# A change to a kernel

A Trainium2 kernel in raw Bass. Each change is traced through the code before it is run; then its result is given, and at the end why.

## The inputs

The reference program's inputs, by name, type and shape:

~~~text
L0_attn_x: float32 [2, 1024, 512]
L0_attn_Wq: float32 [512, 512]
L0_attn_bq: float32 [512]
L0_attn_Wk: float32 [512, 16]
L0_attn_bk: float32 [16]
L0_attn_Wv: float32 [512, 16]
L0_attn_bv: float32 [16]
L0_attn_Wo: float32 [512, 512]
L0_attn_bo: float32 [512]
L0_ffn_w_gate_up: float32 [2752, 512]
L0_ffn_w_down: float32 [512, 1376]
L1_attn_Wq: float32 [512, 512]
L1_attn_Wk: float32 [512, 128]
L1_attn_Wv: float32 [512, 128]
L1_attn_Wo: float32 [512, 512]
L1_ffn_W_base: float32 [512, 512]
L1_ffn_b_base: float32 [512]
L1_ffn_W_router: float32 [8, 512]
L1_ffn_lora_A: float32 [8, 16, 512]
L1_ffn_lora_B: float32 [8, 512, 16]
~~~

## The kernel

This version passes the check below. Parts that the changes do not touch are left out, as marked.

~~~python
from contextlib import ExitStack
import concourse.bass as bass
from concourse import mybir
ALU = mybir.AluOpType
ACT = mybir.ActivationFunctionType
BF16 = mybir.dt.bfloat16
F32 = mybir.dt.float32
F32R = mybir.dt.float32r
U32 = mybir.dt.uint32
AX_X = mybir.AxisListType.X
P = 128
B, N, D = 2, 1024, 512
T = B * N
TT = T // P
KC = D // P
CH = 512
NCH = T // CH
H, DH = 32, 16
HG = 4
NG = H // HG
KT = N // P
QC = N // CH
TPC = CH // P
F = 1376
FT = -(-F // P)
E, R = 8, 16
W_SLOTS = 3
ROUNDS = [list(range(j, min(j + W_SLOTS, FT))) for j in range(0, FT, W_SLOTS)]
EPS = 1e-5
SCALE = 1.0 / DH ** 0.5
MASKED = -1e30
SLOTS = 4
ITERS = B * NG // SLOTS
SP_RING, PQ = 3, 2
P_RING = PQ * HG
BURST_AT = 2
MID_LAG = 2
PARTS = 3
ROWS = 6 * DH
MROWS = 2
XN_RING = [8, TT]
NX = TPC * HG
XI = NX + 1
MAX_END = [0.98, 0.95]
TAIL = [11, 0]
def width_f(j):
    return min(P, F - j * P)
def main_items(causal, qc):
    kts = TPC * (qc + 1) if causal else KT
    return [(kt, h, max(0, kt - TPC * qc) * P if causal else 0) for kt in range(kts) for h in range(HG)]
def weight_views(t, j):
    w = width_f(j)
    gu = KC * 2 * P
    return (t[:, 0:gu].rearrange("p (q c) -> p q c", c=P)[:, :, 0:w], t[0:w, gu:gu + D])
def max_items():
    r = [[(c, qt, h) for qt in range(TPC) for h in range(HG)] for c in range(QC)]
    return r[0] + r[1][:2] + [(0, None, None)] + r[1][2:] + [(1, None, None)]
def max_width(causal, qc, qt):
    return (TPC * qc + qt + 1) * P if causal else N
def build(nc, x, wq0, bq0, wk0, bk0, wv0, bv0, wo0, bo0, wgu, wdn, wq1, wk1, wv1, wo1,
          wbase, bbase, wrt, la, lb, rcos, rsin, out):
    ctx = ExitStack()
    with ctx:
        def sb(name, shape, dt=F32):
            return ctx.enter_context(nc.sbuf_tensor(name, shape, dt))
        def sem(name):
            return ctx.enter_context(nc.semaphore(name))
        qparts = [nc.dram_tensor(f"qparts{l}", [B * H, PARTS * DH, N], BF16, kind="Internal").ap() for l in (0, 1)]
        kparts = [nc.dram_tensor(f"kparts{l}", [B * kv, PARTS * DH, N], BF16, kind="Internal").ap()
                  for l, kv in ((0, 1), (1, NG))]
        numer = [nc.dram_tensor(f"numer{l}", [B * H, DH, N], F32, kind="Internal").ap() for l in (0, 1)]
        inverse = [nc.dram_tensor(f"inverse{l}", [B * H, N], F32, kind="Internal").ap() for l in (0, 1)]
        denom = [nc.dram_tensor(f"denom{l}", [B * H, N], F32, kind="Internal").ap() for l in (0, 1)]
        acc = sb("acc", [P, TT, D])
        xnT = sb("xnT", [P, KC, T])
        w_q = sb("w_q", [P, KC, D])
        w_kv = sb("w_kv", [P, KC, 256])
        w_o = sb("w_o", [P, KC, D])
        bias_q = sb("bias_q", [P, KC])
        bias_kv = sb("bias_kv", [2 * DH, 1])
        bias_o = sb("bias_o", [P, D])
        v_all = sb("v_all", [P, B * NG, KT, DH + 1])
        ident = sb("ident", [P, P])
        identb = sb("identb", [P, P], BF16)
        mask_kq = sb("mask_kq", [P, P], BF16)
        mask_qk = sb("mask_qk", [P, P], BF16)
        iota8u = sb("iota8u", [P, E], U32)
        iota8 = sb("iota8", [P, E])
        stats = sb("stats", [P, TT, 6])
        mv = sb("mv", [P, TT, 2])
        var = sb("var", [P, TT])
        std = sb("std", [P, TT])
        rstd = sb("rstd", [P, TT])
        nwt = sb("nwt", [P, TT])
        with ExitStack() as own:
            def fb(name, shape, dt=F32):
                return own.enter_context(nc.sbuf_tensor(name, shape, dt))
            GU = KC * 2 * P
# ... lines 99 to 111 left out
        AR = 25 * 1024
        arena = sb("arena", [P, AR])
        used = [0]
        def region(cols, dt=F32, parts=P):
            a = used[0]
            used[0] += cols
            assert used[0] <= AR, used[0]
            v = arena[0:parts, a:a + cols]
            return v if dt == F32 else v.bitcast(dt)
        used[0] = W_SLOTS * (GU + D)
# ... lines 122 to 140 left out
        NQ = KC + 1
        used[0] = 0
        q32 = [region(CH) for _ in range(NQ)]
        rest = [region(CH) for _ in range(NQ)]
        part = [region(PARTS * CH // 2, BF16).rearrange("p (s q) -> p s q", s=PARTS) for _ in range(NQ)]
        rope_cos = region(N)
        rope_sin = region(N)
        projection_end = used[0]
        used[0] = 0
        prob = [region(CH) for _ in range(P_RING)]
        o_sb = [region(CH) for _ in range(QC)]
        inv = [region(H * N // P) for _ in range(B)]
        den = [[], [region(N) for _ in range(KC)]]
        den[0].append(region(N))
        assert used[0] <= projection_end
        used[0] = projection_end
        den[0] += [region(N) for _ in range(KC - 1)]
        res = [den[0][i][:, 0:D] for i in range(4)]
        q_slot = [region(HG * N // 2, BF16).rearrange("p (c h q) -> p c h q", c=QC, h=HG) for _ in range(SLOTS)]
        k_slot = [region(N // 2, BF16) for _ in range(SLOTS)]
        v_slot = [region(KT * (DH + 1)).rearrange("p (k d) -> p k d", k=KT) for _ in range(SLOTS)]
        maxes = [region(NX) for _ in range(QC)]
        negm = [region(MROWS * P // 2, BF16).rearrange("p (s q) -> p s q", s=MROWS) for _ in range(QC)]
        ps = ctx.enter_context(nc.psum_tensor("ps", [P, 8 * CH], F32))
        def bank(i, n=1):
            return ps[:, i * CH:(i + n) * CH]
        def sems(l):
            names = (
                     "eps_done sqrt_done xn_ready xn_T xnT_ready acc_biased q_ready q32_ready hi_done rest_ready "
                     "mid_done lo_done v_ready v_done v_slot_ready s_ready p_ready pv_done o_copied x_ready "
                     "x_done mhi_done m_ready inv_ready on_ready0 on_ready1 y2_ready y2_evac wo_hi_done "
                     "wo_ready xo_hi_done xo_ready ").split()
# ... lines 173 to 176 left out
            S = {n: sem(f"{n}_{l}") for n in names}
            S["q_out"] = [sem(f"q_out{m}_{l}") for m in range(NQ)]
            S["slot_in"] = [sem(f"slot_in{u}_{l}") for u in range(SLOTS)]
            S["m_in"] = [sem(f"m_in{c}_{l}") for c in range(QC)]
            S["o_out"] = [sem(f"o_out{c}_{l}") for c in range(QC)]
# ... lines 182 to 189 left out
        L = [sems(0), sems(1)]
# ... lines 191 to 198 left out
        KVW = [DH, NG * DH]
        V_STEPS = [NCH, TT]
        per_group = [sum(len(main_items(l == 1, c)) for c in range(QC)) for l in (0, 1)]
        group_quads = [n // HG for n in per_group]
        block = ctx.enter_context(nc.Block())
        @block.sync
        def _(sp):
# ... lines 206 to 208 left out
            def load_projections(l):
                S = L[l]
# ... lines 211 to 222 left out
            def load_ffn0(js):
                S = L[0]
                for j in js:
                    w = width_f(j)
                    raw = w_raw[:, j % 2, :]
                    gu = raw[:, 0:GU].rearrange("p (k g c) -> p k g c", k=KC, g=2)
                    if j >= 2:
                        sp.wait_ge(S["w_ready"], j - 1)
                    for g in range(2):
                        sp.dma_start(gu[:, :, g, 0:w], wgu[:, g * F + j * P:g * F + j * P + w].rearrange("(k p) n -> p k n", p=P)).then_inc(S["raw_in"][j % 2], 16)
                    sp.dma_start(raw[0:w, GU:GU + D], wdn[j * P:j * P + w, :]).then_inc(S["raw_in"][j % 2], 16)
            def load_ffn1():
                S = L[1]
                r = "(k p) n -> p k n"
                sp.dma_start(w_base, wbase.rearrange(r, p=P)).then_inc(S["wf_in"], 16)
                sp.dma_start(w_ar[:, :, 0:E * R], la.rearrange(r, p=P)).then_inc(S["wf_in"], 16)
                sp.dma_start(w_ar[:, :, E * R:E * R + E], wrt.rearrange(r, p=P)).then_inc(S["wf_in"], 16)
                sp.dma_start(w_lb, lb).then_inc(S["wf_in"], 16)
            def store_parts(l, b):
                S = L[l]
                with sp.Fori(0, QC) as cc:
                    for m in range(NQ):
                        sp.wait_ge(S["lo_done"], (b * QC + cc) * NQ + m + 1)
                        for s in range(PARTS):
                            rows = slice(s * DH, (s + 1) * DH)
                            if m < KC:
                                h0 = b * H + m * (P // DH)
                                dst, src = qparts[l][h0:h0 + P // DH, rows, bass.ts(cc, CH)], part[m][:, s, :]
                            elif l == 0:
                                dst, src = kparts[l][b:b + 1, rows, bass.ts(cc, CH)], part[m][0:DH, s, :]
                            else:
                                dst, src = kparts[l][b * NG:(b + 1) * NG, rows, bass.ts(cc, CH)], part[m][:, s, :]
                            sp.dma_start(dst, src).then_inc(S["q_out"][m], 16)
            def load_slot(l, it, u):
                S = L[l]
                n = it * SLOTS + u
                q = qparts[l][n * HG:(n + 1) * HG, :, :]
                kn = n if l else it // (ITERS // B)
                k = kparts[l][kn:kn + 1, :, :]
                for row, rows in ((0, 3 * DH), (3 * DH, 2 * DH), (5 * DH, DH)):
                    for c in range(QC):
                        sp.dma_start(q_slot[u][row:row + rows, c, :, :],
                                     q[:, 0:rows, c * CH:(c + 1) * CH].rearrange("h r q -> r h q")).then_inc(S["slot_in"][u], 16)
                for row, s in ((0, 0), (1, 0), (2, 0), (3, 1), (4, 1), (5, 2)):
                    sp.dma_start(k_slot[u][row * DH:(row + 1) * DH, :],
                                 k[:, s * DH:(s + 1) * DH, :].rearrange("o d q -> (o d) q")).then_inc(S["slot_in"][u], 16)
            def max_rows(l, u, c, m):
                S = L[l]
                sp.wait_ge(S["m_ready"], m + 1)
                for s in range(MROWS):
                    sp.dma_start(q_slot[u][ROWS + s:ROWS + s + 1, c, :, :].rearrange("o h (t q) -> o (h t) q", q=P),
                                 negm[c][0:NX, s, :]).then_inc(S["m_in"][c], 16)
            def store_o(l, it, u, c):
                S = L[l]
                n = it * SLOTS + u
                sp.wait_ge(S["o_copied"], n * QC + c + 2)
                for h in range(HG):
                    sp.dma_start(numer[l][n * HG + h:n * HG + h + 1, :, c * CH:(c + 1) * CH].rearrange("o d q -> (o d) q"),
                                 o_sb[c][32 * h:32 * h + DH, :]).then_inc(S["o_out"][c], 16)
                sp.dma_start(denom[l][n * HG:(n + 1) * HG, c * CH:(c + 1) * CH],
                             o_sb[c][DH:P:32, :]).then_inc(S["o_out"][c], 16)
            def attention(l):
                S = L[l]
                store_parts(l, 0)
                for m in range(NQ):
                    sp.wait_ge(S["q_out"][m], 16 * PARTS * QC)
                load_slot(l, 0, 0)
                store_parts(l, 1)
                for u in range(1, SLOTS - 1):
                    load_slot(l, 0, u)
                for m in range(NQ):
                    sp.wait_ge(S["q_out"][m], 16 * PARTS * NCH)
                for c in range(1 if TAIL[l] else QC):
                    max_rows(l, 0, c, c)
                def step(it, u, last):
                    n = it * SLOTS + u
                    final = last and u == SLOTS - 1
                    if not (last and u > 0):
                        v = (u + SLOTS - 1) % SLOTS
                        sp.wait_ge(S["pv_done"], n * group_quads[l] + PQ)
                        load_slot(l, it if u == 0 else it + 1, v)
                    if TAIL[l]:
                        max_rows(l, u, 1, n * QC + 1)
                        store_o(l, it, u, 0)
                    if not final:
                        max_rows(l, (u + 1) % SLOTS, 0, (n + 1) * QC)
                    if not TAIL[l]:
                        store_o(l, it, u, 0)
                        if not final:
                            max_rows(l, (u + 1) % SLOTS, 1, (n + 1) * QC + 1)
                    store_o(l, it, u, 1)
                for it in range(ITERS - 1):
                    for u in range(SLOTS):
                        step(it, u, False)
                for u in range(SLOTS):
                    if u == 0:
                        load_output(l, 0)
                    if u == 2:
                        load_inverses(l, 0)
                    step(ITERS - 1, u, True)
                load_output(l, 1)
                load_inverses(l, 1)
                if l == 0:
                    sp.wait_ge(S["acc_biased"], TT)
                    sp.dma_start(bias_o[:, :], bbase.partition_broadcast(P)).then_inc(bias_in[1], 16)
            def load_output(l, b):
                S = L[l]
                for c in range(QC):
                    sp.wait_ge(S["o_out"][c], 80 * NG * (b + 1) + 16)
                heads = slice(b * H, (b + 1) * H)
                sp.dma_start(inv[b], denom[l][heads, :].rearrange("h (a n) -> (h a) n", n=H * N // P)).then_inc(S["den_in"][b], 16)
                for t in range(KC):
                    h0 = b * H + t * (P // DH)
                    sp.dma_start(xnT[:, t, b * N:(b + 1) * N],
                                 numer[l][h0:h0 + P // DH, :, :].rearrange("h d q -> (h d) q")).then_inc(S["num_in"][b * KC + t], 16)
            def load_inverses(l, b):
                S = L[l]
                heads = slice(b * H, (b + 1) * H)
                sp.wait_ge(S["inv_ready"], b + 1)
                sp.dma_start(inverse[l][heads, :].rearrange("h (a n) -> (h a) n", n=H * N // P), inv[b]).then_inc(S["inv_out"][b], 16)
                sp.wait_ge(S["inv_out"][b], 16)
                for t in range(KC):
                    h0 = b * H + t * (P // DH)
                    src = inverse[l][h0:h0 + P // DH, :].rearrange("h (o n) -> h o n", o=1).to_broadcast([P // DH, DH, N])
                    sp.dma_start(den[b][t], src).then_inc(S["num_in"][b * KC + t], 16)
            load_ffn0(range(0, 2))
            load_projections(0)
            load_ffn0(range(2, FT))
            for l in (0, 1):
                S = L[l]
# ... lines 353 to 362 left out
            S = L[1]
# ... lines 364 to 369 left out
        def _(pool):
            pool.memset(ident[:, :], 0.0).then_inc(const_a, 1)
            pool.memset(identb[:, :], 0.0).then_inc(const_a, 1)
            pool.memset(mask_kq[:, :], 0.0).then_inc(const_a, 1)
            pool.memset(mask_qk[:, :], 0.0).then_inc(const_a, 1)
            pool.memset(v_all[:, :, :, DH:DH + 1], 1.0).then_inc(const_a, 1)
            pool.wait_ge(const_a, 5)
            for m in (ident, identb):
                pool.affine_select(out=m[:, :], in_=m[:, :], compare_op=ALU.not_equal, fill=1.0, base=0,
# ... lines 379 to 381 left out
            pool.affine_select(out=mask_qk[:, :], in_=mask_qk[:, :], compare_op=ALU.is_ge, fill=MASKED, base=0,
                               pattern=[[-1, P]], channel_multiplier=1).then_inc(const_b, 1)
            pool.iota(iota8u[:, :], pattern=[[1, E]], base=0, channel_multiplier=0).then_inc(iota_done, 1)
            pool.wait_ge(iota_done, 1)
            pool.tensor_copy(iota8[:, :], iota8u[:, :]).then_inc(iota_done, 1)
            for l in (0, 1):
                S = L[l]
                pool.wait_ge(bias_in[l], 16)
                for t in range(TT):
                    pool.wait_ge(S["xn_ready"], t + 1)
                    pool.tensor_tensor(acc[:, t, :], acc[:, t, :], bias_o[:, :], ALU.add).then_inc(S["acc_biased"], 1)
                for c in range(NCH):
                    for m in range(NQ):
                        rows = DH if (m == KC and l == 0) else P
                        pool.wait_ge(S["mid_done"], c * NQ + m + 1)
                        pool.tensor_tensor(part[m][0:rows, 2, :], rest[m][0:rows, :], part[m][0:rows, 1, :],
                                           ALU.subtract).then_inc(S["lo_done"], 1)
                    if c == 0:
                        pool.wait_ge(S["lo_done"], NQ)
                        for u in range(SLOTS):
                            pool.memset(k_slot[u][ROWS:ROWS + MROWS, :], 1.0).then_inc(S["v_slot_ready"], 1)
                        pool.wait_ge(S["v_slot_ready"], SLOTS)
                pool.wait_ge(S["v_done"], V_STEPS[l])
                def v_stage(it, u):
                    n = it * SLOTS + u
                    vn = n if l else it // (ITERS // B)
                    pool.tensor_copy(v_slot[u], v_all[:, vn, :, :]).then_inc(S["v_slot_ready"], 1)
                pool.wait_ge(S["lo_done"], NCH * NQ)
                for u in range(SLOTS):
                    v_stage(0, u)
                for it in range(1, ITERS):
                    for u in range(SLOTS):
                        pool.wait_ge(S["pv_done"], (it * SLOTS + u - SLOTS + 1) * group_quads[l] + PQ)
                        v_stage(it, u)
                for t in range(KC):
                    pool.wait_ge(S["num_in"][t], 16 * 2)
                    o = xnT[:, t, 0:N]
                    pool.tensor_tensor(o, o, den[0][t], ALU.mult).then_inc(S["on_ready0"], 1)
        @block.scalar
        def _(act):
            for l in (0, 1):
                S = L[l]
                def deviation(l, g):
                    act.wait_ge(L[l]["eps_done"], g + 1)
                    act.activation(std[:, g * TPC:(g + 1) * TPC], var[:, g * TPC:(g + 1) * TPC], ACT.Sqrt).then_inc(L[l]["sqrt_done"], 1)
                def copy_T(g):
                    for t in range(g * TPC, (g + 1) * TPC):
                        act.wait_ge(S["xn_T"], t + 1)
                        act.activation(xnT[:, :, t * P:(t + 1) * P], bank(t % 2).rearrange("p (k q) -> p k q", k=KC), ACT.Copy).then_inc(S["xnT_ready"], 1)
# ... lines 431 to 443 left out
                    def x_high(p, tokens):
                        act.activation(x_hi[:, p, :, :], xnT[:, :, tokens], ACT.Copy).then_inc(S["xhi_done"], 1)
# ... lines 446 to 473 left out
                def middle(i):
                    m = i % NQ
                    rows = DH if (m == KC and l == 0) else P
                    act.wait_ge(S["rest_ready"], i + 1)
                    act.activation(part[m][0:rows, 1, :], rest[m][0:rows, :], ACT.Copy).then_inc(S["mid_done"], 1)
# ... lines 479 to 489 left out
                for t in range(TT if l else 0):
                    b, kt = divmod(t, KT)
                    act.wait_ge(S["v_ready"], t + 1)
                    src = bank(5 + t % 3)[:, 0:KVW[l]].rearrange("p (h d) -> p h d", h=NG)
                    act.activation(v_all[:, b * NG:(b + 1) * NG, kt, 0:DH], src, ACT.Copy).then_inc(S["v_done"], 1)
                    if t in (KT, KT + 2):
                        middle(NCH * NQ - MID_LAG + (t - KT) // 2)
                if l == 0:
                    for i in range(NCH * NQ - MID_LAG, NCH * NQ):
# ... lines 499 to 503 left out
                for c in range(QC):
                    act.sem_inc(S["o_out"][c], 16)
                act.sem_inc(S["p_ready"], SP_RING)
                def attend():
                    local = 0
                    def copy_o(n, c, through):
                        act.wait_ge(S["pv_done"], through + PQ)
                        act.wait_ge(S["o_out"][c], n * 80 + 16)
                        act.activation(o_sb[c], bank(7), ACT.Copy).then_inc(S["o_copied"], 1)
                    before = None
                    for n in range(B * NG):
                        for c in range(QC):
                            for i, (kt, h, q0) in enumerate(items[c]):
                                act.wait_ge(S["s_ready"], local + 1)
                                if h == 0:
                                    act.wait_ge(S["pv_done"], local // HG + 1)
                                act.activation(prob[local % P_RING][:, q0:CH], bank(local % SP_RING)[:, q0:CH],
                                               ACT.Exp, scale=SCALE).then_inc(S["p_ready"], 1)
                                local += 1
                                if i == BURST_AT and before:
                                    copy_o(*before)
                                if n == B * NG - 1 and c == 0 and i >= P_RING and i % 2 == 0 and (i - P_RING) // 2 < KC:
                                    k = (i - P_RING) // 2
                                    act.activation(wo_hi[:, k, :], w_o[:, k, :], ACT.Copy).then_inc(S["wo_hi_done"], 1)
                            before = (n, c, local // HG)
                    copy_o(*before)
                attend()
                for c in range(NCH):
                    if c < QC:
                        act.wait_ge(S["on_ready0"], KC)
                    else:
                        act.wait_ge(S["on_ready1"], KC * (c - QC + 1))
                    if c >= 2:
                        act.wait_ge(S["y2_ready"], (c - 1) * TPC)
                    act.activation(xo_hi[:, c % 2, :, :], xnT[:, :, c * CH:(c + 1) * CH], ACT.Copy).then_inc(S["xo_hi_done"], 1)
                    if l == 0 and c == 2:
                        deviation(1, 0)
        @block.vector
        def _(dve):
            made = [0]
            def chained(ins):
                ins.then_inc(dve_chain, 1)
                made[0] += 1
            def wait_chain():
                dve.wait_ge(dve_chain, made[0])
            def normalise(l, g):
                S = L[l]
# ... lines 551 to 557 left out
                wait_chain()
                dve.tensor_scalar(var[:, q], mv[:, q, 1], EPS, None, ALU.add).then_inc(S["eps_done"], 1)
                dve.wait_ge(S["sqrt_done"], g + 1)
                chained(dve.reciprocal(rstd[:, q], std[:, q]))
# ... lines 562 to 578 left out
            for l in (0, 1):
                S = L[l]
                if l == 0:
                    def x_low(p, tokens, n):
                        dve.wait_ge(S["xhi_done"], n)
                        dve.tensor_tensor(x_lo[:, p, :, :], xnT[:, :, tokens], x_hi[:, p, :, :].bitcast(F32),
                                          ALU.subtract).then_inc(S["xc_ready"], 1)
                    dve.wait_ge(S["xnT_ready"], TT)
                    x_low(0, slice(0, CH), 1)
                    for r, js in enumerate(ROUNDS):
                        for n, j in enumerate(js):
                            dve.wait_ge(S["whi_done"], 2 * (j + 1))
                            last = None
                            for raw, hi, lo in zip(weight_views(w_raw[:, j % 2, :], j), weight_views(w_hi[:, n, :], j),
                                                   weight_views(w_lo[:, n, :], j)):
                                last = dve.tensor_tensor(lo, raw, hi.bitcast(F32), ALU.subtract)
                            last.then_inc(S["w_ready"], 1)
                        with dve.Fori(0, NCH // 2) as i:
                            for half in range(2):
# ... lines 598 to 617 left out
                else:
# ... lines 619 to 632 left out
                    dve.wait_ge(S["egap_done"], 1)
                    dve.tensor_scalar(esum, egap, 1.0, None, ALU.add).then_inc(dve_chain, 1)
                    made[0] += 1
                    dve.wait_ge(dve_chain, made[0])
                    dve.reciprocal(winv, esum).then_inc(dve_chain, 1)
                    made[0] += 1
                    dve.wait_ge(dve_chain, made[0])
                    dve.tensor_scalar(wt1, winv, 2.0, None, ALU.mult).then_inc(dve_chain, 1)
                    made[0] += 1
                    dve.wait_ge(dve_chain, made[0])
# ... lines 643 to 664 left out
                def take_v(c):
                    dve.wait_ge(S["v_ready"], c + 1)
                    src = bank(5 + c % 3)[:, 0:2 * DH * TPC].rearrange("p (t d) -> p t d", t=TPC)
                    k0 = c % QC * TPC
                    dve.tensor_copy(v_all[:, c // QC, k0:k0 + TPC, 0:DH], src[:, :, DH:2 * DH]).then_inc(S["v_done"], 1)
                for c in range(NCH):
                    pos = slice(c % QC * CH, (c % QC + 1) * CH)
# ... lines 672 to 692 left out
                if l == 0:
                    take_v(NCH - 1)
                def maxima(n):
                    for e, (c, qt, h) in enumerate(max_items()):
                        j = n * (QC * XI) + e
                        src = bank(3 + 2 * (e % 2), 2)
                        dve.wait_ge(S["x_ready"], j + 1)
                        if qt is not None:
                            dve.tensor_reduce(maxes[c][:, h * TPC + qt:h * TPC + qt + 1], src[:, 0:max_width(l == 1, c, qt)],
                                              AX_X, ALU.max).then_inc(S["x_done"], 1)
                            continue
                        if not (isinstance(n, int) and n == 0):
                            dve.wait_ge(S["m_in"][c], n * (16 * MROWS))
                        mt = src[0:NX, 0:P]
                        dve.tensor_scalar(negm[c][0:NX, 0, :], mt, -1.0, None, ALU.mult).then_inc(S["mhi_done"], 1)
                        dve.wait_ge(S["mhi_done"], n * QC + c + 1)
                        dve.scalar_tensor_tensor(negm[c][0:NX, 1, :], mt, -1.0, negm[c][0:NX, 0, :], ALU.mult,
                                                 ALU.subtract).then_inc(S["m_ready"], 1)
                        dve.wait_ge(S["m_ready"], n * QC + c + 1)
                        dve.sem_inc(S["x_done"], 1)
                maxima(0)
                def invert(b):
                    dve.wait_ge(S["den_in"][b], 16)
                    dve.reciprocal(inv[b], inv[b]).then_inc(S["inv_ready"], 1)
                for n in range(1, B * NG - 2):
                    maxima(n)
                invert(0)
                maxima(B * NG - 2)
                maxima(B * NG - 1)
                def low(c):
                    dve.wait_ge(S["xo_hi_done"], c + 1)
                    dve.tensor_tensor(xo_lo[:, c % 2, :, :], xnT[:, :, c * CH:(c + 1) * CH], xo_hi[:, c % 2, :, :].bitcast(F32),
                                      ALU.subtract).then_inc(S["xo_ready"], 1)
                dve.wait_ge(S["wo_hi_done"], KC)
                dve.tensor_tensor(wo_lo, w_o[:, :, :], wo_hi.bitcast(F32), ALU.subtract).then_inc(S["wo_ready"], 1)
                low(0)
                invert(1)
                low(1)
                for half in range(QC):
                    for t in range(KC):
                        if half == 0:
                            dve.wait_ge(S["num_in"][KC + t], 16 * 2)
                        o = xnT[:, t, N + half * CH:N + (half + 1) * CH]
                        dve.tensor_tensor(o, o, den[1][t][:, half * CH:(half + 1) * CH], ALU.mult).then_inc(S["on_ready1"], 1)
                for t in range(TT):
                    dve.wait_ge(S["y2_ready"], t + 1)
# ... lines 739 to 752 left out
        def _(pe):
            def passes(out_, hi_w, lo_w, hi_x, lo_x, start, stop):
                pe.matmul(out_, hi_w, hi_x, start=start, stop=False)
                pe.matmul(out_, hi_w, lo_x, start=False, stop=False)
                return pe.matmul(out_, lo_w, hi_x, start=False, stop=stop)
            pe.wait_ge(const_b, 4)
            for l in (0, 1):
                S = L[l]
                if l == 1:
                    pe.wait_ge(L[0]["y2_evac"], 10)
                for t in range(TT):
# ... lines 764 to 766 left out
                    for k in range(KC):
                        last = pe.transpose(bank(t % 2)[:, k * P:(k + 1) * P], xn[l][t % XN_RING[l]][:, k * P:(k + 1) * P], ident[:, :])
                    last.then_inc(S["xn_T"], 1)
                pe.wait_ge(S["xnT_ready"], TT)
                if l == 1:
                    pe.wait_ge(L[0]["y2_evac"], TT)
                if l == 0:
                    pe.sem_inc(S["hid_done"], 1)
                    pe.sem_inc(S["y_evac"], 1)
                    def chunk_of_round(r, js, c, p):
                        base = NCH * W_SLOTS * r + c * len(js)
                        def down(n):
                            w = width_f(js[n])
                            pe.wait_ge(S["hid_done"], base + n + 2)
                            if n == 0:
                                pe.wait_ge(S["y_evac"], TT * r + c * TPC + 1)
                            for t in range(TPC):
                                q = slice(t * P, (t + 1) * P)
                                last = passes(bank(4 + t), h_hi[0:w, n % 2, q], h_lo[0:w, n % 2, q], w_hi[0:w, n, GU:GU + D],
                                              w_lo[0:w, n, GU:GU + D], n == 0, n == len(js) - 1)
                                if n == len(js) - 1:
                                    last.then_inc(S["y_ready"], 1)
                        pe.wait_ge(S["xc_ready"], NCH * r + c + 1)
                        for n, j in enumerate(js):
# ... lines 791 to 793 left out
                            for g in range(2):
                                for k in range(KC):
                                    f0 = (2 * k + g) * P
                                    last = passes(bank(2 * g + n % 2)[0:w, :], w_hi[:, n, f0:f0 + w], w_lo[:, n, f0:f0 + w],
                                                  x_hi[:, p, k, :], x_lo[:, p, k, :], k == 0, k == KC - 1)
                            last.then_inc(S["gu_ready"], 1)
                            if n >= 1:
                                down(n - 1)
# ... lines 802 to 806 left out
                else:
                    pe.wait_ge(S["wf_in"], 16 * 4)
                    for t in range(TT):
                        if t >= 2:
                            pe.wait_ge(S["hl_sb"], t - 1)
                        for k in range(KC):
                            last = pe.matmul(bank(t % 2)[:, 0:E * R + E], xnT[:, k, t * P:(t + 1) * P], w_ar[:, k, :],
                                             start=(k == 0), stop=(k == KC - 1))
                        last.then_inc(S["hl_ready"], 1)
                    pe.wait_ge(S["hl_sb"], TT)
                    def base_product(t):
                        if t >= 6:
                            pe.wait_ge(S["b_evac"], t - 5)
                        for k in range(KC):
                            pe.matmul(bank(2 + t % 6), xnT[:, k, t * P:(t + 1) * P], w_base[:, k, :], start=(k == 0), stop=False)
                    def lora_product(t):
                        pe.wait_ge(S["hwT_sb"], t + 1)
                        pe.matmul(bank(2 + t % 6), hwT[:, t, :], w_lb, start=False, stop=True).then_inc(S["b_ready"], 1)
                    for t in range(6):
                        base_product(t)
# ... lines 827 to 837 left out
                if l == 0:
                    pe.wait_ge(S["y_evac"], TT * len(ROUNDS) + 1)
                else:
                    pe.wait_ge(S["b_evac"], TT)
                kw = KVW[l]
                def transpose_v(c):
                    pe.wait_ge(S["q32_ready"], (c + 1) * NQ)
                    if c >= 3:
                        pe.wait_ge(S["v_done"], c - 2)
                    for t in range(TPC):
                        last = pe.transpose(bank(5 + c % 3)[:, 2 * DH * t:2 * DH * (t + 1)], q32[KC][0:2 * DH, t * P:(t + 1) * P],
                                            ident[0:2 * DH, 0:2 * DH])
                    last.then_inc(S["v_ready"], 1)
                for c in range(NCH):
                    if c:
                        pe.wait_ge(S["q32_ready"], c * NQ)
                    for m in range(NQ):
                        for k in range(KC):
                            wide = P if m < KC or l else 2 * kw
                            w = w_q[:, k, m * P:(m + 1) * P] if m < KC else w_kv[:, k, 0:wide]
                            last = pe.matmul(bank(m)[0:wide, :], w, xnT[:, k, c * CH:(c + 1) * CH],
                                             start=(k == 0), stop=(k == KC - 1))
                        last.then_inc(S["q_ready"], 1)
                        if l == 0 and c and m == 0:
                            transpose_v(c - 1)
                if l == 0:
                    transpose_v(NCH - 1)
                for t in range(TT if l else 0):
                    if t >= 3:
                        pe.wait_ge(S["v_done"], t - 2)
                    for k in range(KC):
                        last = pe.matmul(bank(5 + t % 3)[:, 0:kw], xnT[:, k, t * P:(t + 1) * P], w_kv[:, k, kw:2 * kw],
                                         start=(k == 0), stop=(k == KC - 1))
                    last.then_inc(S["v_ready"], 1)
                pe.wait_ge(S["v_done"], V_STEPS[l])
                pe.wait_ge(S["q32_ready"], NCH * NQ)
# ... lines 874 to 876 left out
                pe.sem_inc(S["o_copied"], 1)
                pe.sem_inc(S["pv_done"], PQ)
                XL = max_items()
                def max_pieces():
                    r = []
                    for e, (c, qt, h) in enumerate(XL):
                        w = 1 if qt is None else max_width(causal, c, qt)
                        r += [(e, k0, min(w, k0 + CH), w) for k0 in range(0, w, CH)]
                    return r
                XP = max_pieces()
# ... lines 887 to 889 left out
                def pace(pieces):
                    cost = [400 if XL[e][1] is None else w + 100 for e, k0, k1, w in pieces]
                    starts, cum = [], 0
                    for (e, k0, k1, w), c in zip(pieces, cost):
                        starts.append(cum)
                        cum += c if k1 == w else 0
                    return [a * MAX_END[l] * group_items / cum for a in starts]
                steps = pace(tail + head)
                def max_piece(n, u, piece):
                    e, k0, k1, w = piece
                    c, qt, h = XL[e]
                    dst = bank(3 + 2 * (e % 2), 2)
                    j = n * len(XL) + e
                    if k0 == 0 and not (isinstance(j, int) and j < 2):
                        pe.wait_ge(S["x_done"], j - 1 if e < len(XL) - 1 else j)
                    if qt is None:
                        pe.transpose(dst[0:NX, 0:P], maxes[c], ident[:, :]).then_inc(S["x_ready"], 1)
                        return
                    diag = causal and k1 == w
                    last = pe.matmul(dst[:, k0:k1], q_slot[u][0:ROWS, c, h, qt * P:(qt + 1) * P], k_slot[u][0:ROWS, k0:k1],
                                     start=True, stop=not diag)
                    if diag:
                        last = pe.matmul(dst[:, w - P:w], identb[:, :], mask_qk[:, :], start=False, stop=True)
                    if k1 == w:
                        last.then_inc(S["x_ready"], 1)
                def attend():
                    pending = []
                    local = 0
                    def pv_quad():
                        quad = [pending.pop(0) for _ in range(HG)]
                        pe.wait_ge(S["p_ready"], quad[-1][0] + 1 + SP_RING)
                        for idx, n, c, kt, h, q0, nkt in quad:
                            if kt == 0 and h == 0:
                                pe.wait_ge(S["o_copied"], n * QC + c + 1)
                            mm = pe.matmul(bank(7)[32 * h:32 * h + DH + 1, q0:CH], v_slot[n % SLOTS][:, kt, :], prob[idx % P_RING][:, q0:CH],
                                           start=(kt == 0), stop=(kt == nkt - 1), tile_position=(0, 32 * h))
                        mm.then_inc(S["pv_done"], 1)
                    for n in range(B * NG):
                        u = n % SLOTS
                        has_next = n < B * NG - 1
                        pe.wait_ge(S["v_slot_ready"], n + 1 + SLOTS)
                        done = 0
                        i_g = 0
                        for c in range(QC):
                            nkt = len(items[c]) // HG
                            for i, (kt, h, q0) in enumerate(items[c]):
                                if i == 0:
                                    pe.wait_ge(S["m_in"][c], (n + 1) * (16 * MROWS))
                                slot = local % SP_RING
                                pe.wait_ge(S["p_ready"], local + 1)
                                diag = causal and kt >= TPC * c
                                mm = pe.matmul(bank(slot)[:, q0:CH], k_slot[u][0:ROWS + MROWS, kt * P:(kt + 1) * P],
                                               q_slot[u][0:ROWS + MROWS, c, h, q0:CH], start=True, stop=not diag)
                                if diag:
                                    mm = pe.matmul(bank(slot)[:, q0:q0 + P], identb[:, :], mask_kq[:, :], start=False, stop=True)
                                mm.then_inc(S["s_ready"], 1)
                                pending.append((local, n, c, kt, h, q0, nkt))
                                local += 1
                                i_g += 1
                                while done < len(tail + head if has_next else tail) and steps[done] < i_g:
                                    if done < len(tail):
                                        max_piece(n, u, tail[done])
                                    else:
                                        v = (n + 1) % SLOTS
                                        if done == len(tail):
                                            pe.wait_ge(S["slot_in"][v], ((n + 1) // SLOTS + 1) * (16 * 12))
                                        max_piece(n + 1, v, head[done - len(tail)])
                                    done += 1
                                if h == BURST_AT and len(pending) > HG:
                                    pv_quad()
                    while pending:
                        pv_quad()
                pe.wait_ge(S["slot_in"][0], 16 * 12)
                pe.wait_ge(S["v_slot_ready"], SLOTS)
                for piece in head:
                    max_piece(0, 0, piece)
                attend()
                pe.wait_ge(S["o_copied"], B * NG * QC + 1)
                pe.wait_ge(S["wo_ready"], 1)
                for t in range(TT):
                    c, q = t // TPC, slice(t % TPC * P, (t % TPC + 1) * P)
                    pe.wait_ge(S["xo_ready"], c + 1)
                    if t >= 8:
                        pe.wait_ge(S["y2_evac"], t - 7)
                    for k in range(KC):
                        last = passes(bank(t % 8), xo_hi[:, c % 2, k, q], xo_lo[:, c % 2, k, q], wo_hi[:, k, :], wo_lo[:, k, :], k == 0, k == KC - 1)
                    last.then_inc(S["y2_ready"], 1)
def kernel(**inputs):
    import numpy as _np
# ... lines 979 to 981 left out
    def flat(name):
        return _np.ascontiguousarray(inputs[name])
# ... lines 984 to 996 left out
    angle = (_np.arange(N, dtype=_np.float32)[None, :] * _np.tile(_np.repeat(freq, 2), P // DH)[:, None]).astype(_np.float32)
# ... lines 998 to 1002 left out
    for name, a in laid.items():
        arrays[f"in_{name}"] = a
        args.append(nc.dram_tensor(f"in_{name}", a.shape, _mybir.dt.from_np(a.dtype), kind="ExternalInput").ap())
    args.append(nc.dram_tensor("out_0", (T, D), F32, kind="ExternalOutput").ap())
# ... lines 1007 to 1010 left out
~~~

## The check

Each version is built for the chip and then run in the instruction-level simulator with its race detector on. The run must end, and the outputs must be finite and agree with the reference within bounds. A version can fail by a data race, a semaphore race, a deadlock, NaN or inf, wrong values, a read of memory that it has not written, or a refusal by the build. The simulator fills memory that was never written with NaN and refuses most reads of bytes that still belong to an earlier tile.

## Change 1, to the kernel above

~~~diff
--- before.py
+++ after.py
@@ -29,11 +29,12 @@
 EPS = 1e-5
 SCALE = 1.0 / DH ** 0.5
 MASKED = -1e30
-SLOTS = 4
-ITERS = B * NG // SLOTS
-SP_RING, PQ = 3, 2
+SLOTS = 3
+GROUPS = B * NG
+SP_RING, PQ = 3, 4
 P_RING = PQ * HG
 BURST_AT = 2
+BURST = 2
 MID_LAG = 2
 PARTS = 3
 ROWS = 6 * DH
@@ -79,7 +80,7 @@
         bias_q = sb("bias_q", [P, KC])
         bias_kv = sb("bias_kv", [2 * DH, 1])
         bias_o = sb("bias_o", [P, D])
-        v_all = sb("v_all", [P, B * NG, KT, DH + 1])
+        v_all = sb("v_all", [P, GROUPS, KT, DH + 1])
         ident = sb("ident", [P, P])
         identb = sb("identb", [P, P], BF16)
         mask_kq = sb("mask_kq", [P, P], BF16)
@@ -150,14 +151,19 @@
         prob = [region(CH) for _ in range(P_RING)]
         o_sb = [region(CH) for _ in range(QC)]
         inv = [region(H * N // P) for _ in range(B)]
-        den = [[], [region(N) for _ in range(KC)]]
-        den[0].append(region(N))
-        assert used[0] <= projection_end
+        den = [[region(N)], [arena[:, (KC + i) * N:(KC + i + 1) * N] for i in range(KC)]]
+        assert 2 * KC * N <= P_RING * CH and used[0] <= projection_end
         used[0] = projection_end
         den[0] += [region(N) for _ in range(KC - 1)]
         res = [den[0][i][:, 0:D] for i in range(4)]
-        q_slot = [region(HG * N // 2, BF16).rearrange("p (c h q) -> p c h q", c=QC, h=HG) for _ in range(SLOTS)]
-        k_slot = [region(N // 2, BF16) for _ in range(SLOTS)]
+        LAST = (GROUPS - 1) % SLOTS
+        q_slot, k_slot = [None] * SLOTS, [None] * SLOTS
+        slot_order = [u for u in range(SLOTS) if u != LAST]
+        for u in slot_order:
+            q_slot[u] = region(HG * N // 2, BF16).rearrange("p (c h q) -> p c h q", c=QC, h=HG)
+        for u in slot_order + [LAST]:
+            k_slot[u] = region(N // 2, BF16)
+        q_slot[LAST] = region(HG * N // 2, BF16).rearrange("p (c h q) -> p c h q", c=QC, h=HG)
         v_slot = [region(KT * (DH + 1)).rearrange("p (k d) -> p k d", k=KT) for _ in range(SLOTS)]
         maxes = [region(NX) for _ in range(QC)]
         negm = [region(MROWS * P // 2, BF16).rearrange("p (s q) -> p s q", s=MROWS) for _ in range(QC)]
@@ -253,11 +259,11 @@
                             else:
                                 dst, src = kparts[l][b * NG:(b + 1) * NG, rows, bass.ts(cc, CH)], part[m][:, s, :]
                             sp.dma_start(dst, src).then_inc(S["q_out"][m], 16)
-            def load_slot(l, it, u):
-                S = L[l]
-                n = it * SLOTS + u
+            def load_slot(l, n):
+                S = L[l]
+                u = n % SLOTS
                 q = qparts[l][n * HG:(n + 1) * HG, :, :]
-                kn = n if l else it // (ITERS // B)
+                kn = n if l else n // NG
                 k = kparts[l][kn:kn + 1, :, :]
                 for row, rows in ((0, 3 * DH), (3 * DH, 2 * DH), (5 * DH, DH)):
                     for c in range(QC):
@@ -272,9 +278,8 @@
                 for s in range(MROWS):
                     sp.dma_start(q_slot[u][ROWS + s:ROWS + s + 1, c, :, :].rearrange("o h (t q) -> o (h t) q", q=P),
                                  negm[c][0:NX, s, :]).then_inc(S["m_in"][c], 16)
-            def store_o(l, it, u, c):
-                S = L[l]
-                n = it * SLOTS + u
+            def store_o(l, n, c):
+                S = L[l]
                 sp.wait_ge(S["o_copied"], n * QC + c + 2)
                 for h in range(HG):
                     sp.dma_start(numer[l][n * HG + h:n * HG + h + 1, :, c * CH:(c + 1) * CH].rearrange("o d q -> (o d) q"),
@@ -286,40 +291,34 @@
                 store_parts(l, 0)
                 for m in range(NQ):
                     sp.wait_ge(S["q_out"][m], 16 * PARTS * QC)
-                load_slot(l, 0, 0)
+                load_slot(l, 0)
                 store_parts(l, 1)
-                for u in range(1, SLOTS - 1):
-                    load_slot(l, 0, u)
+                for n in range(1, SLOTS - 1):
+                    load_slot(l, n)
                 for m in range(NQ):
                     sp.wait_ge(S["q_out"][m], 16 * PARTS * NCH)
                 for c in range(1 if TAIL[l] else QC):
                     max_rows(l, 0, c, c)
-                def step(it, u, last):
-                    n = it * SLOTS + u
-                    final = last and u == SLOTS - 1
-                    if not (last and u > 0):
-                        v = (u + SLOTS - 1) % SLOTS
+                for n in range(GROUPS):
+                    u, v = n % SLOTS, (n + 1) % SLOTS
+                    if n == GROUPS - 4:
+                        load_output(l, 0)
+                    if n == GROUPS - 2:
+                        load_inverses(l, 0)
+                    final = n == GROUPS - 1
+                    if n + SLOTS - 1 < GROUPS:
                         sp.wait_ge(S["pv_done"], n * group_quads[l] + PQ)
-                        load_slot(l, it if u == 0 else it + 1, v)
+                        load_slot(l, n + SLOTS - 1)
                     if TAIL[l]:
                         max_rows(l, u, 1, n * QC + 1)
-                        store_o(l, it, u, 0)
+                        store_o(l, n, 0)
                     if not final:
-                        max_rows(l, (u + 1) % SLOTS, 0, (n + 1) * QC)
+                        max_rows(l, v, 0, (n + 1) * QC)
                     if not TAIL[l]:
-                        store_o(l, it, u, 0)
+                        store_o(l, n, 0)
                         if not final:
-                            max_rows(l, (u + 1) % SLOTS, 1, (n + 1) * QC + 1)
-                    store_o(l, it, u, 1)
-                for it in range(ITERS - 1):
-                    for u in range(SLOTS):
-                        step(it, u, False)
-                for u in range(SLOTS):
-                    if u == 0:
-                        load_output(l, 0)
-                    if u == 2:
-                        load_inverses(l, 0)
-                    step(ITERS - 1, u, True)
+                            max_rows(l, v, 1, (n + 1) * QC + 1)
+                    store_o(l, n, 1)
                 load_output(l, 1)
                 load_inverses(l, 1)
                 if l == 0:
@@ -402,17 +401,11 @@
                             pool.memset(k_slot[u][ROWS:ROWS + MROWS, :], 1.0).then_inc(S["v_slot_ready"], 1)
                         pool.wait_ge(S["v_slot_ready"], SLOTS)
                 pool.wait_ge(S["v_done"], V_STEPS[l])
-                def v_stage(it, u):
-                    n = it * SLOTS + u
-                    vn = n if l else it // (ITERS // B)
-                    pool.tensor_copy(v_slot[u], v_all[:, vn, :, :]).then_inc(S["v_slot_ready"], 1)
                 pool.wait_ge(S["lo_done"], NCH * NQ)
-                for u in range(SLOTS):
-                    v_stage(0, u)
-                for it in range(1, ITERS):
-                    for u in range(SLOTS):
-                        pool.wait_ge(S["pv_done"], (it * SLOTS + u - SLOTS + 1) * group_quads[l] + PQ)
-                        v_stage(it, u)
+                for n in range(GROUPS):
+                    if n >= SLOTS:
+                        pool.wait_ge(S["pv_done"], (n - SLOTS + 1) * group_quads[l] + PQ)
+                    pool.tensor_copy(v_slot[n % SLOTS], v_all[:, n if l else n // NG, :, :]).then_inc(S["v_slot_ready"], 1)
                 for t in range(KC):
                     pool.wait_ge(S["num_in"][t], 16 * 2)
                     o = xnT[:, t, 0:N]
@@ -511,7 +504,7 @@
                         act.wait_ge(S["o_out"][c], n * 80 + 16)
                         act.activation(o_sb[c], bank(7), ACT.Copy).then_inc(S["o_copied"], 1)
                     before = None
-                    for n in range(B * NG):
+                    for n in range(GROUPS):
                         for c in range(QC):
                             for i, (kt, h, q0) in enumerate(items[c]):
                                 act.wait_ge(S["s_ready"], local + 1)
@@ -522,7 +515,7 @@
                                 local += 1
                                 if i == BURST_AT and before:
                                     copy_o(*before)
-                                if n == B * NG - 1 and c == 0 and i >= P_RING and i % 2 == 0 and (i - P_RING) // 2 < KC:
+                                if n == GROUPS - 1 and c == 0 and i >= P_RING and i % 2 == 0 and (i - P_RING) // 2 < KC:
                                     k = (i - P_RING) // 2
                                     act.activation(wo_hi[:, k, :], w_o[:, k, :], ACT.Copy).then_inc(S["wo_hi_done"], 1)
                             before = (n, c, local // HG)
@@ -714,11 +707,11 @@
                 def invert(b):
                     dve.wait_ge(S["den_in"][b], 16)
                     dve.reciprocal(inv[b], inv[b]).then_inc(S["inv_ready"], 1)
-                for n in range(1, B * NG - 2):
+                for n in range(1, GROUPS - 2):
                     maxima(n)
                 invert(0)
-                maxima(B * NG - 2)
-                maxima(B * NG - 1)
+                maxima(GROUPS - 2)
+                maxima(GROUPS - 1)
                 def low(c):
                     dve.wait_ge(S["xo_hi_done"], c + 1)
                     dve.tensor_tensor(xo_lo[:, c % 2, :, :], xnT[:, :, c * CH:(c + 1) * CH], xo_hi[:, c % 2, :, :].bitcast(F32),
@@ -924,9 +917,9 @@
                             mm = pe.matmul(bank(7)[32 * h:32 * h + DH + 1, q0:CH], v_slot[n % SLOTS][:, kt, :], prob[idx % P_RING][:, q0:CH],
                                            start=(kt == 0), stop=(kt == nkt - 1), tile_position=(0, 32 * h))
                         mm.then_inc(S["pv_done"], 1)
-                    for n in range(B * NG):
+                    for n in range(GROUPS):
                         u = n % SLOTS
-                        has_next = n < B * NG - 1
+                        has_next = n < GROUPS - 1
                         pe.wait_ge(S["v_slot_ready"], n + 1 + SLOTS)
                         done = 0
                         i_g = 0
@@ -955,8 +948,9 @@
                                             pe.wait_ge(S["slot_in"][v], ((n + 1) // SLOTS + 1) * (16 * 12))
                                         max_piece(n + 1, v, head[done - len(tail)])
                                     done += 1
-                                if h == BURST_AT and len(pending) > HG:
-                                    pv_quad()
+                                if h == BURST_AT and len(pending) > BURST * HG:
+                                    for _ in range(BURST):
+                                        pv_quad()
                     while pending:
                         pv_quad()
                 pe.wait_ge(S["slot_in"][0], 16 * 12)
@@ -964,7 +958,7 @@
                 for piece in head:
                     max_piece(0, 0, piece)
                 attend()
-                pe.wait_ge(S["o_copied"], B * NG * QC + 1)
+                pe.wait_ge(S["o_copied"], GROUPS * QC + 1)
                 pe.wait_ge(S["wo_ready"], 1)
                 for t in range(TT):
                     c, q = t // TPC, slice(t % TPC * P, (t % TPC + 1) * P)
~~~

### Trace

1. Hunks in order.
- Constants: SLOTS 4→3, GROUPS = 16 replaces ITERS, PQ 2→4, so P_RING = PQ*HG goes 8→16. BURST = 2 is new.
- `v_all`: GROUPS for B*NG, same shape.
- Arena: `den[1]` becomes views at columns 4096..8192; `den[0][0]` moves; slot order is rebuilt around LAST.
- SP: `load_slot(l, n)`, `store_o(l, n, c)` and the step loop are flattened; slots are n % 3. Touches `slot_in`, `m_in`, `pv_done`, `o_out`.
- Pool: `v_stage` is flattened, `v_slot[n % SLOTS]`.
- ACT: names only in the text, but the `wo_hi` condition uses P_RING.
- DVE: names only.
- PE: names, and two `pv_quad()` per burst; touches bank 7, `prob`, `pv_done`.
- PE tail wait: GROUPS * QC + 1, still 33.

2. Arena layout. `prob` is 16*512 = 8192 columns, `o_sb` 1024, `inv` 2*256 = 512, `den[0][0]` 1024: the sum is 10752. The projection part is 2560 + 2560 + 5*768 + 2048 = 11008. Both parts of `assert 2 * KC * N <= P_RING * CH and used[0] <= projection_end` hold (8192 <= 8192, 10752 <= 11008). Then come 3*1024 for `den[0]`, 3*2048 + 3*512 for slots, 3*136 for v, 34 and 256: 22458 of 25600 columns. Space is sufficient for the printed regions. The regions of `wo_hi`, `wo_lo`, `xo_hi`, `xo_lo` are in omitted lines, so their overlap with the slots cannot be judged.

3. Does `den[1]` over `prob[8..15]` collide with a PV read? `load_inverses(l, 1)` comes after `store_o(l, 15, 1)`, which waits for `o_copied` >= 15*2 + 1 + 2 = 33. That copy waits for `pv_done` >= through + PQ, so every PV has completed. The `wait_ge(S["o_copied"], n * QC + c + 2)` orders it.

4. Slot loading on SP. Groups 0 and 1 are loaded first. At n=0 the wait is `pv_done` >= 4, met by the initial `sem_inc`, and group 2 goes to slot 2. At n=1 in layer 0 the wait is 16 + 4 = 20, meaning all quads of group 0 are done, and group 3 goes to slot 0. At n=13 group 15 goes to slot 0, whose last user, group 12, is covered by `13 * group_quads + PQ`. From n=14 nothing is loaded. The S and max matmuls of a group are issued before its last PV, and the Trainium skill's TensorE page says matmuls complete in program order, so the wait covers them too.

5. Counts of `slot_in`. A load has 6 q DMAs and 6 k DMAs, 12*16 = 192. PE asks for ((n+1)//3 + 1)*192. For group 15 that is 6*192, and slot 0 receives groups 0, 3, 6, 9, 12, 15: six loads. For group 14, 14//3 + 1 = 5 and slot 2 receives 2, 5, 8, 11, 14. Equal. Two loads of one slot are not in flight together, because the later one waits on PV that used the earlier one.

6. Pool. `v_slot_ready` gets SLOTS from the memsets, then one per group. PE waits n + 1 + 3. Group 3 waits for `pv_done` >= 1*group_quads + 4, so group 0 is finished. Group 15 waits for 13 groups, and its slot was last used by group 12. These agree.

7. Does the burst of two quads stall? Call Q the running quad. After the append at h == 2, pending is 4*(Q - done) + 3. At Q=0 it is 3, Q=1 gives 7, Q=2 gives 11 > 8, and quads 0 and 1 go. At Q=4 quads 2 and 3 go. ACT at quad 4 asks `pv_done` >= 5, so quad 0 must be done, which the burst at Q=2 gives. For that burst, PE needs `p_ready` >= 7+1+3, exps 0..7, whose scores were already issued. A chunk starts at Q0, always even (layer 0: 8 and 8 quads; layer 1: 4 and 8). The burst at Q0 finishes Q0-2 and Q0-1, exactly what `copy_o` after i=2 waits for. The burst at Q0+2 opens the new chunk in bank 7 after `o_copied`. No stall here, and PQ=4 quads of `prob` are protected by the h == 0 wait.

8. SP's position of `load_output(l, 0)` at n=12 and `load_inverses(l, 0)` at n=14. The former waits `o_out[c]` >= 80*8 + 16, stores of groups 0..7, long issued. The latter waits for `inv_ready` >= 1, after `maxima(13)`, whose `m_in` waits concern rows of group 12, which SP issued earlier. The positions are also 12 and 14 under the old four-step loop.

9. Now the other readers of P_RING. ACT has:
`if n == GROUPS - 1 and c == 0 and i >= P_RING and i % 2 == 0 and (i - P_RING) // 2 < KC:`
followed by `act.activation(wo_hi[:, k, :], ...).then_inc(S["wo_hi_done"], 1)`.
Does c == 0 have enough items once P_RING is 16? For layer 0, `main_items(False, 0)` has kts = KT = 8, 8*4 = 32 items, i = 0..31. The condition holds at i = 16, 18, 20, 22, k = 0..3: four increments.

10. For layer 1, `main_items(True, 0)` has kts = TPC*(0+1) = 4, 4*4 = 16 items, i = 0..15. `per_group` shows that layer 1 is the causal one. `i >= 16` is never true. With the old P_RING = 8, i = 8, 10, 12, 14 gave exactly k = 0..3. Now none of the four copies is issued and L[1]["wo_hi_done"] gets no increment from this place.

11. Who else could raise it? `items` itself is built in omitted lines, but `per_group` and `main_items` fix its lengths, as `group_quads` is used for the waits. `sems(l)` makes a semaphore per layer, so layer 0's four increments do not count. No printed line increments `wo_hi_done` elsewhere.

12. Following the wait: DVE in layer 1, after `maxima(GROUPS - 1)`, executes `dve.wait_ge(S["wo_hi_done"], KC)`, needing 4 with the count at 0. It never issues `wo_lo`, so `wo_ready` stays 0 and PE stays at `pe.wait_ge(S["wo_ready"], 1)`. `invert(1)` is not reached either, so SP stays in `load_inverses(1, 1)` at `inv_ready` >= 2. ACT waits for `y2_ready` or `on_ready1`. Nothing releases any of them.

13. Weighing. The printed ring, slot and burst counts close. The unseen placement of `wo_hi` and its companions could bring a race in layer 0, but no printed line shows one. The missing `wo_hi` copies in layer 1 are certain on every schedule: the condition cannot be met with 16 items and P_RING 16. The forecast is a hang late in layer 1, with DVE waiting on `wo_hi_done`.

Verdict before the run: it deadlocks (chance of passing: 3 in 100).

### Result

The version deadlocked.

~~~text
DeadlockException: Deadlock detected!
simulate(): machine quiescent with 17 timeline(s) still parked — deadlock:
  core 0 I-10834: parked on SemWait { wait: SyncWait { sync_type: semaphore, id: 199, ant_name: Some("wo_hi_done_1"), wait_mode: sem_ge_imm, wait_value: Some(4), wait_reg: None }, receive_overhead_ns: 7 }
  core 0 I-1559: parked on SemWait { wait: SyncWait { sync_type: semaphore, id: 194, ant_name: Some("inv_ready_1"), wait_mode: sem_ge_imm, wait_value: Some(2), wait_reg: None }, receive_overhead_ns: 0 }
  core 0 I-22848: parked on SemWait { wait: SyncWait { sync_type: semaphore, id: 200, ant_name: Some("wo_ready_1"), wait_mode: sem_ge_imm, wait_value: Some(1), wait_reg: None }, receive_overhead_ns: 12 }
[cut]
~~~

## Trying a fix

Steps 10 to 12 found this fault. `wo_hi_done_1` needs 4 and is never raised, because `i >= P_RING` exceeds layer 1's 16 first-chunk items. The waits on `wo_ready_1` >= 1 and `inv_ready_1` >= 2 follow. The message is cut after these three.

~~~diff
--- before.py
+++ after.py
@@ -516,5 +516,5 @@
                                 if i == BURST_AT and before:
                                     copy_o(*before)
-                                if n == GROUPS - 1 and c == 0 and i >= P_RING and i % 2 == 0 and (i - P_RING) // 2 < KC:
+                                if n == GROUPS - 1 and c == QC - 1 and i >= P_RING and i % 2 == 0 and (i - P_RING) // 2 < KC:
                                     k = (i - P_RING) // 2
                                     act.activation(wo_hi[:, k, :], w_o[:, k, :], ACT.Copy).then_inc(S["wo_hi_done"], 1)
~~~

The last chunk has 32 items in both layers, so i = 16, 18, 20 and 22 give exactly four increments. The copies only move later, behind the same ring wait, so any earlier reader of the memory under `wo_hi` stays protected. DVE waits for them after its last maxima, on which no later score depends. The remaining risk is the unseen placement of `wo_hi` and its companions, and a second fault in layer 1's tail, which has not yet run. Chance of passing: 85 in 100.

The patched version passed the check.

The patched version passed in the simulator and was not run on a chip. The copies are issued again, so the patch cures the fault. Layer 0's copies, which were issued in chunk 0, are now issued in chunk 1 as well. "on which no later score depends" holds of the wait for the copies, not of `maxima(GROUPS - 1)`: chunk 1's scores need its rows through `m_in`. No printed line shows another place to mend.

## Why change 1 failed

The rule comes from the code: `S = L[l]` gives each layer its own `wo_hi_done`, and `dve.wait_ge(S["wo_hi_done"], KC)` needs four copies in each. Before the change, `P_RING` = 8 let layer 1 copy at `i` = 8, 10, 12, 14, with group 14's PVs already finished.

A chip would hang too: no instruction raises the semaphore. The Trainium skill's page on debugging hangs lists unsatisfiable waits as a cause.

The trace in hindsight. Step 10 decided it, and steps 11 and 12 carried it to the wait that parks DVE.

Step 1 is false where it says that `den[0][0]` moves. Before the change it followed `prob` (4096 columns), `o_sb` (1024), `inv` (512) and `den[1]` (4096), so it began at column 9728; after it, it follows 8192 + 1024 + 512 columns, which is again 9728. Nothing in the forecast rests on it.

Step 2 is false in one figure: `maxes` takes `NX` = 16 columns twice, 32 and not 34, so the total is 22456 and not 22458 of 25600. Its conclusion that the space suffices stands.

Step 12 leaves one place open: "ACT waits for `y2_ready` or `on_ready1`". It is the second. ACT passes `c` = 0 and 1 on `on_ready0`, then at `c` = 2 meets the `on_ready1` >= 4 wait before any `y2_ready` wait. The printed part of the message does not show this timeline.

Step 11 relied on `items`, built in left-out lines, following `main_items`; the result agrees. The doubt in steps 2 and 13 about where `wo_hi` lies is eased: the patched version, with the same arena, clears the check. Its copies come later than the change had them in layer 0, so it does not test the earlier timing there.

To carry over. When a ring constant grows, evaluate every loop condition that reuses it as a start index against the shortest trip count, here the causal layer's chunk 0, and recount the increments that a fixed wait expects.
